# A change to a kernel

A Trainium2 kernel in raw Bass. Each change is traced through the code before it is run; then its result is given, and at the end why.

## The kernel

This version passes the check below. Parts that the changes do not touch are left out, as marked.

~~~python
from contextlib import ExitStack
import numpy as np
import concourse.bass as bass
from concourse import mybir
F32 = mybir.dt.float32
BF16 = mybir.dt.bfloat16
I32 = mybir.dt.int32
U32 = mybir.dt.uint32
U8 = mybir.dt.uint8
ALU = mybir.AluOpType
ACT = mybir.ActivationFunctionType
AX = mybir.AxisListType.X
ENG = mybir.EngineType
P = 128
N, D, H, L, FF = 3125, 128, 8, 2, 512
HD = D // H
E = 103125
BLOCKS = -(-N // P)
NP = BLOCKS * P
TAIL = N - (BLOCKS - 1) * P
TILES = -(-E // P)
G = 4
# ... lines 23 to 29 left out
MAIN = MAIN_GROUPS * G
TILES_P = SEAMS + MAIN
HOTS = 2 * SEAM_GROUPS + MAIN_GROUPS
ROW_END, ROW_BEGIN, ROW_MAIN = 0, 32, 32 + SEAMS
SC = -(-(ROW_MAIN + MAIN) // P)
TC = -(-TILES_P // P)
BODY = 4
BODIES = HOTS // BODY
FC = FF // P
# ... lines 39 to 42 left out
KV = 2 * D
AGG = D + H
# ... lines 45 to 48 left out
CHUNK_SIZES = (3, 3, 3, 3, 3, 3, 3, 2, 2)
CHUNKS = [(sum(CHUNK_SIZES[:c]), size) for c, size in enumerate(CHUNK_SIZES)]
NCH = len(CHUNKS)
CB = max(CHUNK_SIZES)
# ... lines 53 to 55 left out
READY = [ready(c) for c in range(NCH)]
BASE = [r + 1 for r in READY]
HT = 52
HSTEPS = -(-TILES // HT)
HP = HT // PAIR
HE = HSTEPS * HT
W_POS, W_QKV, W_O, W_1, W_2 = 0, D, 4 * D, 5 * D, 5 * D + FF
# ... lines 63 to 67 left out
W_ALL = V_ROWS + RC
PARTS = 3
# ... lines 70 to 81 stand in the diff
def gathers(n):
    return min(G, TILES - n % GROUPS * G)
# ... lines 84 to 102 left out
def blocks_by(c):
    return CHUNKS[c][0] + CHUNKS[c][1]
def turn_numbers():
    turns, used = {}, [0] * 8
    def use(phase, c, what, k):
        turns[phase, c, what] = (k, used[k])
# ... lines 109 to 118 stand in the diff
        use(0, c, "T", (3, 6, 7, 1)[c % 4])
        for k in ROWS_AFTER.get(c, ()):
            use(0, k, "rows", 4 + k % 2)
    for i in range(len(KV_PAIRS)):
# ... lines 123 to 128 stand in the diff
                a, b = (4, 6) if c == NCH - 1 else (3, 1) if c == NCH - 2 else (1, 3)
                at = s - BASE[c]
                if at == PE_OUT:
                    use(phase, c, "out", a)
                elif at == PE_O:
                    use(phase, c, "o", b)
# ... lines 135 to 150 left out
TURN = turn_numbers()
def build(nc, x_in, src_flat, src_tiles, dst_tiles, dst_last, weights, out):
    with ExitStack() as ctx:
        def sb(name, shape, dt=F32):
            return ctx.enter_context(nc.sbuf_tensor(name, shape, dt))
        def sem(name):
            return ctx.enter_context(nc.semaphore(name))
        bank = [ctx.enter_context(nc.psum_tensor(f"bank{i}", [P, 512], F32)) for i in range(8)]
        kv_table = [nc.dram_tensor(f"kv_table{l}", [NP, KV], F32, kind="Internal").ap() for l in range(L)]
# ... lines 160 to 163 left out
        ident = sb("ident", [P, P])
# ... lines 165 to 167 left out
        zeros = sb("zeros", [P, G * H])
# ... lines 169 to 179 left out
        xnT = sb("xnT", [P, 2, CB * P])
        qkv = sb("qkv", [P, 2, CB, 3 * D])
        hT = sb("hT", [P, FC, CB * P])
        qp = sb("qp", [P, BLOCKS, 3, D], BF16)
# ... lines 184 to 190 stand in the diff
        rstd = sb("rstd", [P, BLOCKS])
        shift = sb("shift", [P, BLOCKS])
        x_sums = sb("x_sums", [P, 2, BLOCKS])
        loop_att = sb("loop_att", [P, BLOCKS * H])
        loop_nan = sb("loop_nan", [P, BLOCKS * H], U8)
        rsum = sb("rsum", [P, BLOCKS, H])
        rel = sb("rel", [P, SC * P])
        srcidx = sb("srcidx", [P, SC * P], U32)
# ... lines 199 to 208 left out
        msg = sb("msg", [P, 2, G, AGG])
# ... lines 210 to 222 left out
        after = sb("after", [BLOCKS, 1])
        backward = sb("backward", [BLOCKS, BLOCKS])
        placed = sb("placed", [BLOCKS, BLOCKS])
# ... lines 226 to 240 left out
        deg = sb("deg", [P, 2, BLOCKS])
# ... lines 242 to 244 left out
        spare = onehot[:].rearrange("p o g c -> p (o g c)")
# ... lines 246 to 248 left out
        src_nat = qkv[:].rearrange("p u b c -> p (u b c)")[:, 0:HE].bitcast(I32)
        spare = agg[:].rearrange("p b c -> p (b c)")
        low_i = spare[:, 0:HE].bitcast(I32)
        high_i = spare[:, HE:2 * HE].bitcast(I32)
        xn_nat = spare[:, 0:NP].rearrange("p (b c) -> p b c", c=D)
# ... lines 254 to 260 stand in the diff
        spare = spare[:, 2 * HE:2 * HE + 8 * SC * P].bitcast(F32)
        step_dst, step_src = (spare[:, k * SC * P:(k + 1) * SC * P].bitcast(I32) for k in range(2))
        step_dst_f, step_src_f = (spare[:, k * SC * P:(k + 1) * SC * P] for k in (2, 3))
        spare = kvr[:].rearrange("p r g c -> p (r g c)")
        kv_nat = spare[:, G * KV:G * KV + BLOCKS * KV].rearrange("p (b c) -> p b c", c=KV)
        spare = spare.bitcast(BF16)
        digit = spare[:, 0:LO * HP].rearrange("p (n t) -> p n t", t=HP)
# ... lines 268 to 276 stand in the diff
        degT = xn[0:BLOCKS, 0, 0, :]
        q_nat = qkv[:].rearrange("p u b c -> p u (b c)")[:, :, 0:G * D].rearrange("p u (b c) -> p u b c", c=D)
# ... lines 279 to 298 left out
        s_degT_ps = sem("s_degT_ps")
        s_degT = sem("s_degT")
        s_degR_ps = sem("s_degR_ps")
        s_degR = sem("s_degR")
# ... lines 303 to 314 left out
        s_deg = sem("s_deg")
# ... lines 316 to 318 left out
        s_wdeg = sem("s_wdeg")
# ... lines 320 to 331 left out
        s_xn_nat = sem("s_xn_nat")
        s_first_table = sem("s_first_table")
# ... lines 334 to 340 stand in the diff
        s_full = [sem(f"s_full{k}") for k in range(8)]
        s_read = [sem(f"s_read{k}") for k in range(8)]
# ... lines 343 to 352 left out
        s_q1 = sem("s_q1")
        s_r1 = sem("s_r1")
        s_q2 = sem("s_q2")
        s_q3 = sem("s_q3")
        s_table = [sem(f"s_table{u}") for u in range(2)]
        s_loop_att = sem("s_loop_att")
        s_loop_ex = sem("s_loop_ex")
        s_agg0 = sem("s_agg0")
        s_out = sem("s_out")
        s_rel_bf = sem("s_rel_bf")
        s_rel_table = sem("s_rel_table")
# ... lines 364 to 378 left out
        def blocks_of(t, c):
            b0, nb = CHUNKS[c]
            return t[:, b0:b0 + nb, :]
# ... lines 382 to 385 left out
        def full(phase, c, what):
            k, before = TURN[phase, c, what]
            return s_full[k], before + 1
        def read(phase, c, what):
            k, before = TURN[phase, c, what]
            return s_read[k], before + 1
        def buffer(phase, c):
            return (phase * NCH + c) % 2
        def stored(phase, c):
            return 16 * sum(CHUNKS[k][1] for p in range(1, phase + 1) for k in range(NCH)
                            if buffer(p, k) == buffer(phase, c) and (p, k) <= (phase, c))
        def moved(c):
# ... lines 398 to 403 stand in the diff
            each = -(-sums(n) // 2)
            return bank[4 + 2 * (n % 2) + j // each][:, j % each * AGG:(j % each + 1) * AGG]
        ex = bank[0][:, G * H:2 * G * H]
        iota_ps = bank[0][:, P:2 * P]
        counts_ps = bank[2][:, 0:2 * HI]
        degT_ps = bank[2][0:BLOCKS, P:2 * P]
        degR_ps = bank[2][:, 2 * P:2 * P + BLOCKS]
# ... lines 411 to 413 left out
        def read_block_ranks(engine, b0, nb):
            return nc.values_load_multi_w_load_instructions(blockrank[0:1, b0:b0 + nb], engines=(engine,), min_val=0, max_val=BLOCKS - 1,
                                                            skip_runtime_bounds_check_because="how many blocks have fewer steps")[1]
# ... lines 417 to 421 left out
        def read_perm(engine, b0, nb, top=BLOCKS - 1):
            return nc.values_load_multi_w_load_instructions(permrow[0:1, b0:b0 + nb], engines=(engine,), min_val=0, max_val=top,
                                                            skip_runtime_bounds_check_because="the number of the block that has a rank")[1]
        program = ctx.enter_context(nc.Block())
        @program.sync
        def _(sp):
# ... lines 428 to 430 left out
            for k in range(X_LOADS):
                blocks = slice(k * X_BLOCKS, (k + 1) * X_BLOCKS)
# ... lines 433 to 449 left out
            def rel_rows(body):
# ... lines 451 to 454 left out
                if is_seam(group):
                    ends = row_of(group) - ROW_END
                    rows_of = rel_table[ROW_END:ROW_END + 2 * (ROW_BEGIN - ROW_END), :].rearrange("(a h s) e -> a h s e", a=1, h=2)
                    sp.dma_start(to.rearrange("p (h c) -> p h c", h=2),
                                 rows_of[:, :, ends:ends + 2 * G, :].rearrange("a h s e -> a h (s e)").broadcast_to([P, 2, 2 * G * P])).then_inc(s_relT[body % 2], 16)
                else:
                    sp.dma_start(to, rel_table[row_of(group):row_of(group) + BODY * G, :].rearrange("(a s) e -> a (s e)", a=1).broadcast_to([P, BODY * G * P])).then_inc(s_relT[body % 2], 16)
            rel_rows(0)
            rel_rows(1)
            table = kv_table[0].rearrange("(b p) c -> p b c", p=P)
            for i, (b0, nb) in enumerate(KV_PAIRS):
                sp.wait_ge(*read(0, i, "kv"))
                sp.dma_start(table[:, b0:b0 + nb, :], kv_nat[:, b0:b0 + nb, :]).then_inc(s_first_table, 16)
            for c, (b0, nb) in enumerate(NAT):
                ranks = read_block_ranks(ENG.SP, b0, nb)
# ... lines 470 to 482 stand in the diff
            def store_table(l, c):
                b0, nb = CHUNKS[c]
                blocks = read_perm(ENG.SP, b0, nb)
                sp.wait_ge(*read(l, c, last_p(c)))
                table = kv_table[l].rearrange("(b p) c -> p b c", p=P)
                for j, b in enumerate(blocks):
                    sp.dma_start(table[:, bass.ds(b, 1), :], qkv[:, buffer(l, c), j:j + 1, D:3 * D]).then_inc(s_table[buffer(l, c)], 16)
            def store_out(c):
                b0, nb = CHUNKS[c]
                ranks = read_perm(ENG.SP, b0, min(nb, RANKED - b0), RANKED - 1)
                sp.wait_ge(*read(L, c, "y"))
                by_block = out[0:RANKED * P, :].rearrange("(b p) c -> p b c", p=P)
                for j, b in enumerate(ranks):
                    sp.dma_start(by_block[:, bass.ds(b, 1), :], x[:, b0 + j:b0 + j + 1, :]).then_inc(s_out, 16)
                if blocks_by(c) == BLOCKS:
                    sp.dma_start(out[RANKED * P:N, :], x[0:TAIL, RANKED, :]).then_inc(s_out, 16)
            for l in range(L):
                for s in range(SLOTS):
# ... lines 501 to 511 stand in the diff
                            store_out(c)
            sp.wait_ge(s_out, 16 * BLOCKS)
        @program.gpsimd
        def _(pool):
# ... lines 516 to 571 left out
            for k in (2, 3):
                pool.wait_ge(*read(0, k, "rows"))
            for n in range(L * GROUPS):
# ... lines 575 to 577 left out
                elif g == 0:
                    for u in range(2):
                        c = NCH - 1 - u
# ... lines 581 to 588 stand in the diff
        @program.tensor
        def _(pe):
            def claim(phase, c, what):
                k, before = TURN[phase, c, what]
                if before:
                    pe.wait_ge(s_read[k], before)
            def use(phase, c, what):
                return bank[TURN[phase, c, what][0]]
# ... lines 597 to 608 left out
            def fold_bias():
                pe.wait_ge(s_const, CONSTS)
                claim(0, 0, "posT")
                for l in range(L):
                    pe.wait_ge(s_w[l], 16)
                    mm = pe.transpose(use(0, 0, "posT")[:, l * D:(l + 1) * D], w[l][:, W_POS:W_POS + D], ident[:])
                mm.then_inc(full(0, 0, "posT")[0], 1)
                pe.wait_ge(s_pos_bias, L)
                pe.wait_ge(s_wq, L)
                for l in range(L):
# ... lines 619 to 631 stand in the diff
                pe.transpose(use(0, 0, "biasT")[0:PARTS * L * RC, 0:D], bias_f[:], ident[:]).then_inc(full(0, 0, "biasT")[0], 1)
            def turn_ranks():
                pe.wait_ge(s_steprank, 1)
                claim(0, 0, "rankT")
                pe.transpose(use(0, 0, "rankT")[0:SC, 0:P], steprank[:], ident[:]).then_inc(full(0, 0, "rankT")[0], 1)
            def turn_rows(k):
                which, half = divmod(k, 2)
                rows_f = (step_dst_f, step_src_f)[which]
                pe.wait_ge(s_rows_f, 3)
                claim(0, k, "rows")
                for c in range(half * 4, min(SC, (half + 1) * 4)):
                    mm = pe.transpose(use(0, k, "rows")[:, c % 4 * P:(c % 4 + 1) * P], rows_f[:, c * P:(c + 1) * P], ident[:])
                mm.then_inc(full(0, k, "rows")[0], 1)
# ... lines 645 to 659 left out
            def queries(c):
# ... lines 661 to 666 left out
                mm.then_inc(full(0, c, "q")[0], 1)
            for k in range(HSTEPS):
                hist_step(k)
                if k == 1:
                    pe.wait_ge(s_sized, 1)
                    pe.matmul(bank[0][:, BLOCKS:3 * BLOCKS], ones[0:BLOCKS, :], larger[:].rearrange("c k b -> c (k b)"), start=True, stop=True).then_inc(s_begin_ps, 1)
                    pe.wait_ge(s_placed, 1)
# ... lines 674 to 683 stand in the diff
                    turn_nat(c)
                    for which in ROWS_AFTER.get(c, ()):
                        turn_rows(which)
# ... lines 687 to 694 stand in the diff
                mm = pe.matmul(deg_ps, halves[:, (1 - h) * LO:(3 - h) * LO], counts[:, h::2], start=h == 0, stop=h == 1)
            mm.then_inc(s_deg_ps, 1)
            keys_values(1)
            pe.wait_ge(s_degsum, 1)
# ... lines 699 to 710 stand in the diff
                elif which == "ln2":
                    pe.wait_ge(s_xn2, (phase - 1) * BLOCKS + blocks_by(c))
                else:
                    pe.wait_ge(s_xn1, (phase - 1) * BLOCKS + blocks_by(c))
                claim(phase, c, which)
                for j in range(CHUNKS[c][1]):
                    mm = pe.transpose(bank_cols(phase, c, which)[:, j * P:(j + 1) * P], xn[:, buffer(phase, c), j, :], ident[:])
                mm.then_inc(full(phase, c, which)[0], 1)
            def project(phase, c, j):
                pe.wait_ge(*read(phase, c, "ln1"))
# ... lines 721 to 815 left out
        def _(act):
# ... lines 817 to 824 left out
            for b in range(BLOCKS):
                if b % X_BLOCKS == 0:
                    act.wait_ge(s_x[b // X_BLOCKS], 16)
                act.activation(x_nat[:, b, :], x_raw[:, b, :], ACT.Identity, accum_out=x_sums[:, 0, b:b + 1]).then_inc(s_sums_in, 1)
            act.wait_ge(s_mean_in, 1)
            for b in range(BLOCKS):
                act.activation(x_nat[:, b, :], x_raw[:, b, :], ACT.Square, bias=shift[:, b:b + 1], accum_out=x_sums[:, 1, b:b + 1]).then_inc(s_sums_in, 1)
            root_var(s_var_in, 1, mv[:, :, 1], std[:], s_std)
            act.wait_ge(s_shift, 1)
            for b in range(BLOCKS):
# ... lines 835 to 843 stand in the diff
                act.activation(xn_nat[:, b, :], x_nat[:, b, :], ACT.Square, accum_out=x_sums[:, 1, b:b + 1]).then_inc(s_squares, 1)
            root_var(s_var0, 1, mv[:, :, 1], std[:], s_std)
            act.wait_ge(s_shift, 2)
            act.wait_ge(s_squares, BLOCKS)
            for b in range(BLOCKS):
# ... lines 849 to 863 stand in the diff
            act.activation(degstd[:], degsum_ps, ACT.Sqrt, scale=1.0 / (N - 1)).then_inc(s_degstd, 1)
            def q_first_nat(c):
                b0, nb = NAT[c]
                act.wait_ge(*read(0, c, "q"))
                if c >= 2:
                    act.wait_ge(s_qp[c % 2], moved(c - 2))
                act.copy(q_parts[:, c % 2, 0:nb, 0, :], q_nat[:, c % 2, 0:nb, :]).then_inc(s_q1, 1)
            def q_second_nat(c):
# ... lines 872 to 881 stand in the diff
                s_done = read(phase, c, which)[0]
                if which == "out":
                    act.copy(target, bank_cols(phase, c, which)).then_inc(s_done, 1)
                elif which == "ln2":
                    wl = w[phase - 1]
                    act.activation(target, bank_cols(phase, c, which), ACT.Identity, bias=wl[:, V_B2:V_B2 + 1], scale=wl[:, V_G2:V_G2 + 1]).then_inc(s_done, 1)
                else:
                    wl = w[phase]
                    act.activation(target, bank_cols(phase, c, which), ACT.Identity, bias=wl[:, V_B1:V_B1 + 1], scale=wl[:, V_G1:V_G1 + 1]).then_inc(s_done, 1)
            def q_first(phase, c):
                act.wait_ge(*read(phase, c, last_p(c)))
                act.copy(blocks_of(qp[:, :, 0, :], c), qkv[:, buffer(phase, c), 0:CHUNKS[c][1], 0:D]).then_inc(s_q1, 1)
            def q_second(phase, c):
                act.wait_ge(s_r1, turn_no(phase, c))
# ... lines 896 to 902 stand in the diff
                act.wait_ge(*full(phase, c, f"f{f}"))
                if f == 0 and c:
                    act.wait_ge(*full(phase, c - 1, "y"))
                elif f == 0 and phase > 1:
                    act.wait_ge(*full(phase - 1, NCH - 1, "y"))
                act.activation(hT[:, f, 0:nb * P], bank_cols(phase, c, f"f{f}"), ACT.Gelu, bias=w[l][:, V_FF + f:V_FF + f + 1]).then_inc(read(phase, c, f"f{f}")[0], 1)
# ... lines 909 to 914 stand in the diff
                        root_var(s_var2, (phase - 1) * BLOCKS + by, mv[:, b0:by, 1], std[:, b0:by], s_std2)
                    elif at == ACT_LN2:
# ... lines 917 to 934 left out
            def edge_spread(n):
                for h, m in enumerate(hots(n)):
# ... lines 937 to 941 left out
                    act.activation(apart[:], relT[:, m // BODY % 2, r, :], ACT.Abs, bias=minus_p[:]).then_inc(s_apart, 1)
# ... lines 943 to 946 left out
            def edge_exp(n):
                act.wait_ge(s_attc, n + 1)
                act.activation(ex, attc[:, n % 2, :], ACT.Exp).then_inc(s_ex, 1)
                if n >= 2:
                    act.wait_ge(s_agg_ps, n - 1)
# ... lines 952 to 962 stand in the diff
                    if s < GROUPS:
                        edge_exp(n)
# ... lines 965 to 968 left out
        def _(dve):
# ... lines 970 to 1015 left out
            def place_steps():
# ... lines 1017 to 1045 left out
                dve.tensor_scalar(block128[:], stepblock[:], float(P), None, ALU.mult).then_inc(s_block128, 1)
            def scale_queries():
                for l in range(L):
                    dve.wait_ge(s_w[l], 16)
                    dve.tensor_tensor(pos_bias[:, l:l + 1], w[l][:, V_POS:V_POS + 1], w[l][:, V_DEG:V_DEG + 1], ALU.add).then_inc(s_pos_bias, 1)
                    dve.tensor_scalar(w[l][:, W_QKV:W_QKV + D], w[l][:, W_QKV:W_QKV + D], HD ** -0.5, None, ALU.mult).then_inc(s_wq, 1)
                    link(dve.tensor_copy(bias_col[:, l, :], w[l][:, V_ROWS:V_ROWS + RC]))
                    link(dve.tensor_scalar(bias_col[:, l, R_QKV:R_QKV + 1], bias_col[:, l, R_QKV:R_QKV + 1], HD ** -0.5, None, ALU.mult))
            def position_bias():
# ... lines 1055 to 1064 stand in the diff
            link(dve.tensor_tensor(below, last_f[:].unsqueeze(1).broadcast_to([P, BLOCKS - 1, TC]), thr[:].unsqueeze(2).broadcast_to([P, BLOCKS - 1, TC]), ALU.is_lt))
            dve.tensor_reduce(count[:], below, AX, ALU.add).then_inc(s_count, 1)
            dve.wait_ge(s_src, 16)
# ... lines 1068 to 1071 left out
            for k in range(HSTEPS):
# ... lines 1073 to 1082 left out
                elif k == 5:
                    position_bias()
                    dve.wait_ge(*full(0, 0, "rankT"))
# ... lines 1086 to 1092 stand in the diff
            dve.tensor_copy(counts[LO:2 * LO, :], counts_ps[LO:2 * LO, HI:2 * HI]).then_inc(s_counts, 1)
            dve.wait_ge(s_deg_ps, 1)
            dve.scalar_tensor_tensor(out=deg[:, 0, :], in0=deg_ps, scalar=1.0 - (E + N) / N, in1=valid[:], op0=ALU.add, op1=ALU.mult).then_inc(s_deg_in, 1)
            dve.wait_ge(s_degstd, 1)
            link(dve.tensor_scalar(degstd[:], degstd[:], 1e-6, None, ALU.add))
            link(dve.reciprocal(degstd[:], degstd[:]))
# ... lines 1099 to 1112 stand in the diff
            def norm_stats(c, s_var):
                b0, nb = CHUNKS[c]
# ... lines 1115 to 1120 left out
            def normalise(phase, c, s_root, s_inverse, s_done):
# ... lines 1122 to 1126 left out
                for j in range(nb):
                    b = b0 + j
                    dve.tensor_scalar(xn[:, buffer(phase, c), j, :], x[:, b, :], mv[:, b, 0:1], rstd[:, b:b + 1], ALU.subtract, ALU.mult).then_inc(s_done, 1)
                dve.wait_ge(s_done, (phase - 1) * BLOCKS + b0 + nb)
            def attention_norm(phase, c):
                b0, nb = CHUNKS[c]
# ... lines 1133 to 1138 stand in the diff
                dve.wait_ge(s_rsum, m)
                dve.tensor_tensor(by_head(xn[:, buffer(phase, c), 0:nb, :]), by_head(blocks_of(agg[:, :, 0:D], c)),
                                  rsum[:, b0:b0 + nb, :].unsqueeze(3).broadcast_to([P, nb, H, HD]), ALU.mult).then_inc(s_norm, 1)
            def add_to_x(phase, c, which):
                dve.wait_ge(*full(phase, c, which))
                dve.tensor_tensor(blocks_of(x, c), blocks_of(x, c), bank_blocks(phase, c, which), ALU.add).then_inc(read(phase, c, which)[0], 1)
                dve.wait_ge(*read(phase, c, which))
            def add_x0(c):
                dve.tensor_tensor(blocks_of(x, c), blocks_of(x, c), blocks_of(x0, c), ALU.add).then_inc(s_x0_added, 1)
                dve.wait_ge(s_x0_added, c + 1)
            def qkv_out(phase, c, j):
                k = TURN[phase, c, f"p{j}"][0]
# ... lines 1151 to 1158 stand in the diff
            def q_rest(phase, c):
                nb, u = CHUNKS[c][1], buffer(phase, c)
                dve.wait_ge(s_q1, turn_no(phase, c))
                dve.wait_ge(s_q3, turn_no(phase, c) - 2)
                dve.tensor_tensor(qres[:, u, 0:nb, :], qkv[:, u, 0:nb, 0:D], blocks_of(qp[:, :, 0, :], c), ALU.subtract).then_inc(s_r1, 1)
            def q_third(phase, c):
# ... lines 1165 to 1190 stand in the diff
                        add_to_x(phase, c, "o")
                        norm_stats(c, s_var2)
# ... lines 1193 to 1216 left out
            def edge_onehot(n):
                for h, m in enumerate(hots(n)):
                    row = row_of(n, at_begin=h == 1)
                    if m >= OH:
                        dve.wait_ge(s_agg_ps, group_of(m - OH) + 1)
                    dve.tensor_tensor(onehot[:, m % OH, :, :], iota_ps.unsqueeze(1).broadcast_to([P, G, P]),
                                      rel[:, row:row + G].unsqueeze(2).broadcast_to([P, G, P]), ALU.is_equal).then_inc(s_oh, 1)
# ... lines 1224 to 1247 left out
            def edge_iteration(n):
                g = n % GROUPS
                ranks = read_ranks(ENG.DVE, n - 2) if g >= 2 else None
                def add(j):
# ... lines 1252 to 1261 left out
                add(3)
                if g >= 2 and is_seam(n - 2):
                    add(G)
                if n + 2 < L * GROUPS:
                    edge_onehot(n + 2)
# ... lines 1267 to 1276 stand in the diff
                dve.wait_ge(*full(0, c, "q"))
                if c >= 2:
                    dve.wait_ge(s_q1, c - 1)
                for j in range(nb):
                    ins = dve.scalar_tensor_tensor(out=q_nat[:, c % 2, j, :], in0=u_deg[:, 0, 0:D], scalar=deg[:, 0, b0 + j:b0 + j + 1], in1=bank[k][:, j * D:(j + 1) * D], op0=ALU.mult, op1=ALU.add)
                ins.then_inc(s_read[k], 1)
                dve.wait_ge(*read(0, c, "q"))
            def q_rest_nat(c):
                b0, nb = NAT[c]
                dve.wait_ge(s_q1, c + 1)
                dve.wait_ge(s_q3, c)
                dve.tensor_tensor(qres_nat[:, 0:nb, :], q_nat[:, c % 2, 0:nb, :], q_parts[:, c % 2, 0:nb, 0, :], ALU.subtract).then_inc(s_r1, 1)
            def q_third_nat(c):
# ... lines 1290 to 1319 stand in the diff
                        edge_iteration(n)
                    elif s == GROUPS:
                        edge_msg(n - 1)
                        for k in (n - 2, n - 1):
                            ranks = read_ranks(ENG.DVE, k)
                            for j in range(sums(k)):
# ... lines 1326 to 1332 stand in the diff
OUT_SHAPE = (N, D)
def kernel(**inputs):
# ... lines 1335 to 1361 left out
~~~

## The check

Each version is built for the chip and then run in the instruction-level simulator with its race detector on. The run must end, and the outputs must be finite and agree with the reference within bounds. A version can fail by a data race, a semaphore race, a deadlock, NaN or inf, wrong values, a read of memory that it has not written, or a refusal by the build. The simulator fills memory that was never written with NaN and refuses most reads of bytes that still belong to an earlier tile.

## Change 1, to the kernel above

~~~diff
--- before.py
+++ after.py
@@ -70,12 +70,13 @@
 X_LOADS, X_BLOCKS = 5, 5
 NAT = [(b, min(4, BLOCKS - b)) for b in range(0, BLOCKS, 4)]
 NATS = len(NAT)
-ROWS_AFTER = {1: (0,), 3: (1,), 5: (2,), 6: (3,)}
+ROWS_AFTER = {5: (2,), 6: (3,)}
 KV_PAIRS = [(b, min(2, BLOCKS - b)) for b in range(0, BLOCKS, 2)]
 DVE_NORM, DVE_O, DVE_LN2, DVE_Y, DVE_LN1, DVE_QKV, DVE_SCORES, DVE_Q2, DVE_LOOP, DVE_Q3 = 0, 2, 4, 9, 11, 13, 15, 16, 17, 18
 PE_OUT, PE_O, PE_LN2, PE_FF, PE_Y, PE_LN1, PE_QKV = 1, 2, 5, 6, 8, 12, 13
 ACT_OUT, ACT_STD2, ACT_LN2, ACT_FF, ACT_STD1, ACT_LN1, ACT_Q1, ACT_LOOP, ACT_Q2 = 1, 3, 5, 6, 10, 12, 15, 16, 17
 SP_OUT, SP_TABLE = 10, 15
+SP_LOOP1, DVE_LOOP1_Q, DVE_LOOP1_SCORES, ACT_LOOP1, DVE_LOOP1 = -7, -4, -3, -3, -2
 SLOTS = BASE[-1] + DVE_Q3 + 1
 def step_of(n):
     return n // GROUPS, n % GROUPS
@@ -109,10 +110,8 @@
         used[k] += 1
     use(0, 0, "posT", 1)
     use(0, 0, "bias", 4)
-    for l in range(L):
-        use(0, l, "u", 3 + 2 * l)
-    for l in range(L):
-        use(0, l, "fold", 7 - l)
+    use(0, 0, "u", 3)
+    use(0, 0, "fold", 7)
     use(0, 0, "biasT", 4)
     use(0, 0, "rankT", 1)
     for c in range(NATS):
@@ -123,6 +122,10 @@
         use(0, i, "kv", (3, 1, 4, 5, 6, 7)[i % 6])
     for c in range(NATS):
         use(0, c, "q", (1, 4, 5, 6, 7, 3)[c % 6])
+    for k in range(2):
+        use(0, k, "rows", 4 + k)
+    use(0, 1, "u", 6)
+    use(0, 1, "fold", 7)
     for phase in range(1, L + 1):
         for s in range(SLOTS):
             for c in range(NCH):
@@ -184,7 +187,7 @@
         qres = sb("qres", [P, 2, CB, D])
         agg = sb("agg", [P, BLOCKS, AGG])
         loops = sb("loops", [P, BLOCKS, AGG])
-        loops_nat = sb("loops_nat", [P, BLOCKS, AGG])
+        x_nat = sb("x_nat", [P, BLOCKS, D])
         stats = sb("stats", [P, BLOCKS, 6])
         mv = sb("mv", [P, BLOCKS, 2])
         std = sb("std", [P, BLOCKS])
@@ -254,7 +257,7 @@
         spare = loops[:].rearrange("p b c -> p (b c)")
         xnT_nat = spare[:, 0:NP]
         x_raw = spare[:, 0:NP].rearrange("p (b c) -> p b c", c=D)
-        x0 = x_nat = loops_nat[:].rearrange("p b c -> p (b c)")[:, 0:NP].rearrange("p (b c) -> p b c", c=D)
+        x0 = x_nat
         spare = qp[:].rearrange("p b k c -> p (b k c)")
         low = spare[:, 0:HE]
         high = spare[:, HE:2 * HE]
@@ -268,9 +271,10 @@
         oh_high = spare[:, LO * HT:(LO + 2 * HI) * HT].rearrange("p (u i n t) -> p u i n t", u=2, i=PAIR, t=HP)
         oh_low = spare[:, (LO + 2 * HI) * HT:(3 * LO + 2 * HI) * HT].rearrange("p (u i n t) -> p u i n t", u=2, i=PAIR, t=HP)
         rel_bf = prod[:].rearrange("p j d -> p (j d)")[:, 0:SC * P // 2].bitcast(BF16)
-        spare = hT[:].rearrange("p f c -> p (f c)")
+        spare = xnT[:].rearrange("p u c -> p (u c)")
         wposT = spare[:, 0:L * D].rearrange("p (l c) -> p l c", l=L)
         wdeg_wide = spare[:, L * D:2 * L * D].rearrange("p (l c) -> p l c", l=L)
+        spare = hT[:].rearrange("p f c -> p (f c)")
         counts = spare[:, 4 * D:4 * D + HI]
         halves = spare[:, 5 * D:5 * D + 3 * LO]
         q_parts = hT[:].rearrange("p f c -> p (f c)").bitcast(BF16).rearrange("p (u b k c) -> p u b k c", u=2, k=3, c=D)
@@ -334,7 +338,12 @@
         s_zero = sem("s_zero")
         s_qp = [sem(f"s_qp{u}") for u in range(2)]
         s_x_ranked = sem("s_x_ranked")
-        s_loops_ranked = sem("s_loops_ranked")
+        s_loop1_kv = sem("s_loop1_kv")
+        s_loop1_sum = sem("s_loop1_sum")
+        s_loop1_q = sem("s_loop1_q")
+        s_loop1_att = sem("s_loop1_att")
+        s_loop1_ex = sem("s_loop1_ex")
+        s_loop1 = sem("s_loop1")
         s_x0 = sem("s_x0")
         s_looped = sem("s_looped")
         s_x0_added = sem("s_x0_added")
@@ -398,6 +407,8 @@
             return 16 * sum(NAT[k][1] for k in range(c % 2, c + 1, 2))
         def turn_no(phase, c):
             return NATS + (phase - 1) * NCH + c + 1
+        def loop_no(phase, c):
+            return (phase - 1) * NCH + c + 1
         def last_p(c):
             return f"p{CHUNKS[c][1] - 1}"
         def sum_ps(n, j):
@@ -470,13 +481,19 @@
                 sp.wait_ge(s_q3, c + 1)
                 for j, r in enumerate(ranks):
                     sp.dma_start(qp[:, bass.ds(r, 1), :, :], q_parts[:, c % 2, j:j + 1, :, :]).then_inc(s_qp[c % 2], 16)
-            def rank_loops():
-                sp.wait_ge(s_agg0, NATS)
-                for b0, nb in NAT:
-                    for j, r in enumerate(read_block_ranks(ENG.SP, b0, nb)):
-                        sp.dma_start(loops[:, bass.ds(r, 1), :], loops_nat[:, b0 + j:b0 + j + 1, :]).then_inc(s_loops_ranked, 16)
+            def load_loops(c):
+                b0, nb = CHUNKS[c]
+                blocks = read_perm(ENG.SP, b0, nb)
+                if c >= 2:
+                    sp.wait_ge(s_table[buffer(1, c)], stored(1, c - 2))
+                    sp.wait_ge(s_agg0, loop_no(1, c - 2))
+                    sp.wait_ge(s_r1, turn_no(1, c - 2))
+                    sp.wait_ge(s_q1, turn_no(1, c - 2))
+                table = kv_table[0].rearrange("(b p) c -> p b c", p=P)
+                for j, b in enumerate(blocks):
+                    sp.dma_start(qkv[:, buffer(1, c), j:j + 1, D:3 * D], table[:, bass.ds(b, 1), :]).then_inc(s_loop1_kv, 16)
             def load_x0():
-                sp.wait_ge(s_loops_ranked, 16 * BLOCKS)
+                sp.wait_ge(s_x_ranked, 16 * BLOCKS)
                 for b0, nb in NAT:
                     for j, r in enumerate(read_block_ranks(ENG.SP, b0, nb)):
                         sp.dma_start(x0[:, bass.ds(r, 1), :], by_block[:, b0 + j:b0 + j + 1, :]).then_inc(s_x0, 16)
@@ -501,11 +518,11 @@
                     for body in range(2, L * BODIES):
                         if s < GROUPS and group_of((body - 1) * BODY - 1) - 1 == l * GROUPS + s:
                             rel_rows(body)
-                    if (l, s) == (0, BODY):
-                        rank_loops()
-                    elif (l, s) == (0, 2 * BODY):
+                    if (l, s) == (0, 2 * BODY):
                         load_x0()
                     for c in range(NCH):
+                        if l == 0 and s - BASE[c] == SP_LOOP1:
+                            load_loops(c)
                         if l + 1 < L and s - BASE[c] == SP_TABLE:
                             store_table(l + 1, c)
                         if l + 1 == L and s - BASE[c] == SP_OUT:
@@ -581,8 +598,6 @@
                         pool.wait_ge(s_table[buffer(l, c)], stored(l, c))
                 if n >= RING:
                     pool.wait_ge(s_msg, n - RING + 1)
-                elif 1 <= n <= NATS:
-                    pool.wait_ge(s_agg0, n)
                 for j in range(gathers(n)):
                     step = row_of(n, at_begin=True) + j
                     pool.indirect_dma_start(kvr[:, n % RING, j, :], None, kv_table[l], bass.IndirectOffsetOnAxis(ap=srcidx[:, step:step + 1], axis=0)).then_inc(s_kv[n % RING], 16)
@@ -619,13 +634,14 @@
                     for r in range(3):
                         mm = pe.matmul(use(0, 0, "bias")[:, 3 * l + r:3 * l + r + 1], w[l][:, W_QKV + r * D:W_QKV + (r + 1) * D], pos_bias[:, l:l + 1], start=True, stop=True)
                 mm.then_inc(full(0, 0, "bias")[0], 1)
-                for l in range(L):
-                    pe.wait_ge(s_wdeg, l + 1)
-                    pe.matmul(use(0, l, "u")[:, 0:3 * D], wdeg_wide[:, l, :], w[l][:, W_QKV:W_QKV + 3 * D], start=True, stop=True).then_inc(full(0, l, "u")[0], 1)
-            def fold_positions():
+            def fold_degree(l):
+                pe.wait_ge(s_wdeg, l + 1)
+                claim(0, l, "u")
+                pe.matmul(use(0, l, "u")[:, 0:3 * D], wdeg_wide[:, l, :], w[l][:, W_QKV:W_QKV + 3 * D], start=True, stop=True).then_inc(full(0, l, "u")[0], 1)
+            def fold_positions(l):
                 pe.wait_ge(*read(0, 0, "posT"))
-                for l in range(L):
-                    pe.matmul(use(0, l, "fold")[:, 0:3 * D], wposT[:, l, :], w[l][:, W_QKV:W_QKV + 3 * D], start=True, stop=True).then_inc(full(0, l, "fold")[0], 1)
+                claim(0, l, "fold")
+                pe.matmul(use(0, l, "fold")[:, 0:3 * D], wposT[:, l, :], w[l][:, W_QKV:W_QKV + 3 * D], start=True, stop=True).then_inc(full(0, l, "fold")[0], 1)
             def turn_bias():
                 pe.wait_ge(s_split, 2 * PARTS)
                 claim(0, 0, "biasT")
@@ -674,10 +690,11 @@
                     pe.matmul(perm_ps, blockno, placed[:], start=True, stop=True).then_inc(s_perm_ps, 1)
                 elif k == 3:
                     fold_bias()
+                    fold_degree(0)
                 elif k == 4:
                     turn_ranks()
                 elif k == 6:
-                    fold_positions()
+                    fold_positions(0)
                 elif k == 9:
                     turn_bias()
                 for c in {10: (0,), 11: (1,), 12: (2, 3), 13: (4, 5), 14: (6,)}.get(k, ()):
@@ -687,8 +704,7 @@
             for c in range(NATS):
                 pe.wait_ge(*read(0, c, "T"))
             pe.wait_ge(s_bias3, 16 * PARTS)
-            for l in range(L):
-                pe.wait_ge(*read(0, l, "fold"))
+            pe.wait_ge(*read(0, 0, "fold"))
             keys_values(0)
             pe.wait_ge(s_counts, 1)
             for h in range(2):
@@ -699,12 +715,19 @@
             pe.matmul(degsum_ps, ones[:], degsum[:], start=True, stop=True).then_inc(s_degsum_ps, 1)
             for i in range(2, len(KV_PAIRS)):
                 keys_values(i)
+                if i == 6:
+                    pe.wait_ge(s_deg, 1)
+                    pe.transpose(degT_ps, deg[:, 0, :], ident[:]).then_inc(s_degT_ps, 1)
+                elif i == 8:
+                    pe.wait_ge(s_degT, 1)
+                    pe.matmul(degR_ps, degT, placed[:], start=True, stop=True).then_inc(s_degR_ps, 1)
             for c in range(NATS):
                 queries(c)
-            pe.wait_ge(s_deg, 1)
-            pe.transpose(degT_ps, deg[:, 0, :], ident[:]).then_inc(s_degT_ps, 1)
-            pe.wait_ge(s_degT, 1)
-            pe.matmul(degR_ps, degT, placed[:], start=True, stop=True).then_inc(s_degR_ps, 1)
+            for k in range(2):
+                turn_rows(k)
+            for l in range(1, L):
+                fold_degree(l)
+                fold_positions(l)
             def turn(phase, c, which):
                 if which == "out":
                     pe.wait_ge(s_norm, (phase - 1) * NCH + c + 1)
@@ -835,9 +858,10 @@
                 act.activation(x_nat[:, b, :], x_raw[:, b, :], ACT.Relu, bias=shift[:, b:b + 1], scale=rstd[:, b:b + 1], accum_out=x_sums[:, 0, b:b + 1]).then_inc(s_relu, 1)
             act.wait_ge(*full(0, 0, "posT"))
             act.copy(wposT, bank[TURN[0, 0, "posT"][0]][:, 0:L * D].rearrange("p (l c) -> p l c", l=L)).then_inc(read(0, 0, "posT")[0], 1)
-            for l in range(L):
+            def degree_rows(l):
                 act.wait_ge(*full(0, l, "u"))
                 act.copy(u_deg[:, l, :], bank[TURN[0, l, "u"][0]][:, 0:3 * D]).then_inc(read(0, l, "u")[0], 1)
+            degree_rows(0)
             act.wait_ge(s_relu, BLOCKS)
             act.wait_ge(s_digits, 2)
             for b in range(BLOCKS):
@@ -849,15 +873,17 @@
                 act.activation(xn_nat[:, b, :], x_nat[:, b, :], ACT.Identity, bias=shift[:, b:b + 1], scale=rstd[:, b:b + 1]).then_inc(s_xn_nat, 1)
             act.wait_ge(*full(0, 0, "biasT"))
             act.copy(bias_parts[:], bank[TURN[0, 0, "biasT"][0]][0:PARTS * L * RC, 0:D]).then_inc(read(0, 0, "biasT")[0], 1)
+            def rows_out(k):
+                act.wait_ge(*full(0, k, "rows"))
+                cols = slice(k % 2 * 4 * P, min(SC, (k % 2 + 1) * 4) * P)
+                act.copy((rel, srcidx)[k // 2][:, cols], bank[TURN[0, k, "rows"][0]][:, 0:cols.stop - cols.start]).then_inc(read(0, k, "rows")[0], 1)
             for c in range(NATS):
                 cols = slice(NAT[c][0] * P, (NAT[c][0] + NAT[c][1]) * P)
                 act.wait_ge(*full(0, c, "T"))
                 act.activation(xnT_nat[:, cols], bank[TURN[0, c, "T"][0]][:, 0:cols.stop - cols.start], ACT.Identity,
                                bias=w[0][:, V_B1:V_B1 + 1], scale=w[0][:, V_G1:V_G1 + 1]).then_inc(read(0, c, "T")[0], 1)
                 for k in ROWS_AFTER.get(c, ()):
-                    act.wait_ge(*full(0, k, "rows"))
-                    cols = slice(k % 2 * 4 * P, min(SC, (k % 2 + 1) * 4) * P)
-                    act.copy((rel, srcidx)[k // 2][:, cols], bank[TURN[0, k, "rows"][0]][:, 0:cols.stop - cols.start]).then_inc(read(0, k, "rows")[0], 1)
+                    rows_out(k)
             act.wait_ge(s_deg_in, 1)
             act.activation(degsq[:], deg[:, 0, :], ACT.Square, accum_out=degsum[:]).then_inc(s_degsum, 1)
             act.wait_ge(s_degsum_ps, 1)
@@ -872,10 +898,10 @@
                 b0, nb = NAT[c]
                 act.wait_ge(s_r1, c + 1)
                 act.copy(q_parts[:, c % 2, 0:nb, 1, :], qres_nat[:, 0:nb, :]).then_inc(s_q2, 1)
-            def loop_exp_nat(c):
-                b0, nb = NAT[c]
-                act.wait_ge(s_loop_att, c + 1)
-                act.activation(loops_nat[:, b0:b0 + nb, D:AGG], loop_att[:, b0 * H:(b0 + nb) * H].rearrange("p (b h) -> p b h", h=H), ACT.Exp).then_inc(s_loop_ex, 1)
+            def loop1_exp(c):
+                b0, nb = CHUNKS[c]
+                act.wait_ge(s_loop1_att, c + 1)
+                act.activation(loops[:, b0:b0 + nb, D:AGG], loop_att[:, b0 * H:(b0 + nb) * H].rearrange("p (b h) -> p b h", h=H), ACT.Exp).then_inc(s_loop1_ex, 1)
             def untranspose(phase, c, which):
                 act.wait_ge(*full(phase, c, which))
                 target = xnT[:, buffer(phase, c), 0:CHUNKS[c][1] * P]
@@ -896,7 +922,7 @@
                 act.copy(blocks_of(qp[:, :, 1, :], c), qres[:, buffer(phase, c), 0:CHUNKS[c][1], :]).then_inc(s_q2, 1)
             def loop_exp(phase, c):
                 b0, nb = CHUNKS[c]
-                act.wait_ge(s_loop_att, turn_no(phase, c))
+                act.wait_ge(s_loop_att, loop_no(phase, c))
                 act.activation(agg[:, b0:b0 + nb, D:AGG], loop_att[:, b0 * H:(b0 + nb) * H].rearrange("p (b h) -> p b h", h=H), ACT.Exp).then_inc(s_loop_ex, 1)
             def gelu(phase, c, f):
                 l, nb = phase - 1, CHUNKS[c][1]
@@ -909,6 +935,8 @@
             def dense_parts(phase, s):
                 for c in range(NCH):
                     at, b0, by = s - BASE[c], CHUNKS[c][0], blocks_by(c)
+                    if phase == 1 and at == ACT_LOOP1:
+                        loop1_exp(c)
                     if at == ACT_OUT:
                         untranspose(phase, c, "out")
                     elif at == ACT_STD2:
@@ -952,11 +980,13 @@
                 act.activation(msg[:, n % 2, :, D:AGG], attc[:, n % 2, :].rearrange("p (j h) -> p j h", h=H), ACT.Exp).then_inc(s_den, 1)
             edge_spread(0)
             edge_spread(1)
-            act.wait_ge(s_x_ranked, 16 * BLOCKS)
             for c in range(NATS):
                 q_first_nat(c)
-                loop_exp_nat(c)
                 q_second_nat(c)
+            for k in range(2):
+                rows_out(k)
+            for l in range(1, L):
+                degree_rows(l)
             for l in range(L):
                 for s in range(SLOTS):
                     n = l * GROUPS + s
@@ -1055,10 +1085,9 @@
                 dve.wait_ge(*full(0, 0, "bias"))
                 added = bank[TURN[0, 0, "bias"][0]][:, 0:L * 3].rearrange("p (l c) -> p l c", l=L)
                 dve.tensor_tensor(bias_col[:, :, R_QKV:R_QKV + 3], bias_col[:, :, R_QKV:R_QKV + 3], added, ALU.add).then_inc(read(0, 0, "bias")[0], 1)
-            def fold_positions():
-                for l in range(L):
-                    dve.wait_ge(*full(0, l, "fold"))
-                    dve.tensor_tensor(w[l][:, W_QKV:W_QKV + 3 * D], w[l][:, W_QKV:W_QKV + 3 * D], bank[TURN[0, l, "fold"][0]][:, 0:3 * D], ALU.add).then_inc(read(0, l, "fold")[0], 1)
+            def fold_positions(l):
+                dve.wait_ge(*full(0, l, "fold"))
+                dve.tensor_tensor(w[l][:, W_QKV:W_QKV + 3 * D], w[l][:, W_QKV:W_QKV + 3 * D], bank[TURN[0, l, "fold"][0]][:, 0:3 * D], ALU.add).then_inc(read(0, l, "fold")[0], 1)
             dve.wait_ge(s_last, 16)
             link(dve.tensor_copy(last_f[:], last_i[:]))
             dve.wait_ge(s_const, COUNT_CONSTS)
@@ -1086,7 +1115,7 @@
                     dve.tensor_copy(rankT[:], bank[TURN[0, 0, "rankT"][0]][0:SC, 0:P]).then_inc(read(0, 0, "rankT")[0], 1)
                 elif k == 8:
                     first_layer_var()
-                    fold_positions()
+                    fold_positions(0)
                     scale_and_shift(1)
             dve.wait_ge(s_hist_mm, HSTEPS)
             dve.tensor_copy(counts[0:LO, :], counts_ps[0:LO, 0:HI])
@@ -1099,14 +1128,19 @@
             dve.wait_ge(s_deg_in, 1)
             dve.tensor_scalar(deg[:, 0, :], deg[:, 0, :], degstd[:], None, ALU.mult).then_inc(s_deg, 1)
             dve.wait_ge(s_deg, 1)
-            for l in range(L):
-                dve.wait_ge(*read(0, l, "u"))
+            dve.wait_ge(*read(0, 0, "u"))
             for i, (b0, nb) in enumerate(KV_PAIRS):
                 k = TURN[0, i, "kv"][0]
                 dve.wait_ge(*full(0, i, "kv"))
                 for j in range(nb):
                     ins = dve.scalar_tensor_tensor(out=kv_nat[:, b0 + j, :], in0=u_deg[:, 0, D:3 * D], scalar=deg[:, 0, b0 + j:b0 + j + 1], in1=bank[k][:, j * KV:(j + 1) * KV], op0=ALU.mult, op1=ALU.add)
                 ins.then_inc(s_read[k], 1)
+                if i == 2:
+                    dve.wait_ge(s_degT_ps, 1)
+                    dve.tensor_copy(degT, degT_ps).then_inc(s_degT, 1)
+                elif i == 4:
+                    dve.wait_ge(s_degR_ps, 1)
+                    dve.tensor_copy(deg[:, 1, :], degR_ps).then_inc(s_degR, 1)
             def by_head(t):
                 return t.rearrange("p b (h d) -> p b h d", d=HD)
             stats_done = [0]
@@ -1133,6 +1167,7 @@
                 l, m = phase - 1, (phase - 1) * NCH + c + 1
                 dve.wait_ge(s_agg, sums_by(l * GROUPS + READY[c]))
                 if l == 0:
+                    dve.wait_ge(s_loop1, c + 1)
                     dve.tensor_tensor(blocks_of(agg, c), blocks_of(agg, c), blocks_of(loops, c), ALU.add).then_inc(s_looped, 1)
                     dve.wait_ge(s_looped, c + 1)
                 dve.reciprocal(rsum[:, b0:b0 + nb, :], agg[:, b0:b0 + nb, D:AGG]).then_inc(s_rsum, 1)
@@ -1151,8 +1186,10 @@
                 dve.wait_ge(*full(phase, c, f"p{j}"))
                 if j == 0:
                     dve.wait_ge(s_q1, turn_no(phase, c) - 2)
-                    dve.wait_ge(s_agg0, turn_no(phase, c) - 2)
+                    if phase == 1:
+                        dve.wait_ge(s_loop1, c + 1)
                     if c >= 2:
+                        dve.wait_ge(s_agg0, loop_no(phase, c - 2))
                         dve.wait_ge(s_table[buffer(phase, c)], stored(phase, c - 2))
                 r = CHUNKS[c][0] + j
                 dve.scalar_tensor_tensor(out=qkv[:, buffer(phase, c), j, :], in0=u_deg[:, phase, :], scalar=deg[:, 1, r:r + 1], in1=bank[k][:, 0:3 * D], op0=ALU.mult, op1=ALU.add).then_inc(s_read[k], 1)
@@ -1165,26 +1202,55 @@
                 nb, u = CHUNKS[c][1], buffer(phase, c)
                 dve.wait_ge(s_q2, turn_no(phase, c))
                 dve.tensor_tensor(blocks_of(qp[:, :, 2, :], c), qres[:, u, 0:nb, :], blocks_of(qp[:, :, 1, :], c), ALU.subtract).then_inc(s_q3, 1)
-            def self_scores(q, k, b0, nb):
+            def self_scores(q, k, b0, nb, s_done):
                 cols = slice(b0 * H, (b0 + nb) * H)
                 link(dve.tensor_tensor(prod[:, 0:nb, :], q, k, ALU.mult))
                 link(dve.tensor_reduce(loop_att[:, cols], prod[:, 0:nb, :].rearrange("p b (h d) -> p (b h) d", d=HD), AX, ALU.add))
                 link(dve.tensor_tensor(loop_nan[:, cols], loop_att[:, cols], loop_att[:, cols], ALU.not_equal))
                 link(dve.tensor_scalar(loop_att[:, cols], loop_att[:, cols], -50.0, 50.0, ALU.max, ALU.min))
-                dve.copy_predicated(loop_att[:, cols], loop_nan[:, cols], zeros[:, 0:nb * H]).then_inc(s_loop_att, 1)
+                dve.copy_predicated(loop_att[:, cols], loop_nan[:, cols], zeros[:, 0:nb * H]).then_inc(s_done, 1)
             def loop_scores(phase, c):
                 b0, nb = CHUNKS[c]
                 u = buffer(phase, c)
                 dve.wait_ge(*read(phase, c, last_p(c)))
-                self_scores(qkv[:, u, 0:nb, 0:D], qkv[:, u, 0:nb, D:2 * D], b0, nb)
+                self_scores(qkv[:, u, 0:nb, 0:D], qkv[:, u, 0:nb, D:2 * D], b0, nb, s_loop_att)
             def loop_values(phase, c):
                 b0, nb = CHUNKS[c]
-                dve.wait_ge(s_loop_ex, turn_no(phase, c))
+                dve.wait_ge(s_loop_ex, loop_no(phase, c))
                 dve.tensor_tensor(by_head(agg[:, b0:b0 + nb, 0:D]), by_head(qkv[:, buffer(phase, c), 0:nb, 2 * D:3 * D]),
                                   agg[:, b0:b0 + nb, D:AGG].unsqueeze(3).broadcast_to([P, nb, H, HD]), ALU.mult).then_inc(s_agg0, 1)
+            def loop1_queries(c):
+                nb, u = CHUNKS[c][1], buffer(1, c)
+                for k in range(2):
+                    dve.wait_ge(s_qp[k], moved(NATS - 1 - (NATS - 1 - k) % 2))
+                if c >= 2:
+                    dve.wait_ge(s_q1, turn_no(1, c - 2))
+                    dve.wait_ge(s_r1, turn_no(1, c - 2))
+                q = qkv[:, u, 0:nb, 0:D]
+                dve.tensor_tensor(q, blocks_of(qp[:, :, 2, :], c), blocks_of(qp[:, :, 1, :], c), ALU.add).then_inc(s_loop1_sum, 1)
+                dve.wait_ge(s_loop1_sum, c + 1)
+                dve.tensor_tensor(q, q, blocks_of(qp[:, :, 0, :], c), ALU.add).then_inc(s_loop1_q, 1)
+            def loop1_scores(c):
+                b0, nb = CHUNKS[c]
+                u = buffer(1, c)
+                dve.wait_ge(s_loop1_q, c + 1)
+                dve.wait_ge(s_loop1_kv, 16 * blocks_by(c))
+                self_scores(qkv[:, u, 0:nb, 0:D], qkv[:, u, 0:nb, D:2 * D], b0, nb, s_loop1_att)
+            def loop1_values(c):
+                b0, nb = CHUNKS[c]
+                dve.wait_ge(s_loop1_ex, c + 1)
+                dve.tensor_tensor(by_head(loops[:, b0:b0 + nb, 0:D]), by_head(qkv[:, buffer(1, c), 0:nb, 2 * D:3 * D]),
+                                  loops[:, b0:b0 + nb, D:AGG].unsqueeze(3).broadcast_to([P, nb, H, HD]), ALU.mult).then_inc(s_loop1, 1)
             def dense_parts(phase, s):
                 for c in range(NCH):
                     at, nb = s - BASE[c], CHUNKS[c][1]
+                    if phase == 1:
+                        if at == DVE_LOOP1_Q:
+                            loop1_queries(c)
+                        elif at == DVE_LOOP1_SCORES:
+                            loop1_scores(c)
+                        elif at == DVE_LOOP1:
+                            loop1_values(c)
                     if at == DVE_NORM:
                         attention_norm(phase, c)
                     elif at == DVE_O:
@@ -1267,10 +1333,6 @@
                 edge_guard(n)
             dve.tensor_copy(iota_ps, iota_free[:]).then_inc(s_iota_ps, 1)
             dve.wait_ge(s_iota_ps, 1)
-            for k in range(2):
-                dve.wait_ge(*read(0, k, "rows"))
-            edge_onehot(0)
-            edge_onehot(1)
             def queries_nat(c):
                 b0, nb = NAT[c]
                 k = TURN[0, c, "q"][0]
@@ -1290,30 +1352,25 @@
                 b0, nb = NAT[c]
                 dve.wait_ge(s_q2, c + 1)
                 dve.tensor_tensor(q_parts[:, c % 2, 0:nb, 2, :], qres_nat[:, 0:nb, :], q_parts[:, c % 2, 0:nb, 1, :], ALU.subtract).then_inc(s_q3, 1)
-            def loop_values_nat(c):
-                b0, nb = NAT[c]
-                dve.wait_ge(s_loop_ex, c + 1)
-                dve.tensor_tensor(by_head(loops_nat[:, b0:b0 + nb, 0:D]), by_head(kv_nat[:, b0:b0 + nb, D:KV]),
-                                  loops_nat[:, b0:b0 + nb, D:AGG].unsqueeze(3).broadcast_to([P, nb, H, HD]), ALU.mult).then_inc(s_agg0, 1)
-            dve.wait_ge(s_rel_table, 16)
             for c in range(NATS + 1):
                 if c < NATS:
-                    b0, nb = NAT[c]
                     queries_nat(c)
-                    self_scores(q_nat[:, c % 2, 0:nb, :], kv_nat[:, b0:b0 + nb, 0:D], b0, nb)
                 if c >= 1:
-                    loop_values_nat(c - 1)
                     q_third_nat(c - 1)
                 if c < NATS:
                     q_rest_nat(c)
-            dve.wait_ge(s_degT_ps, 1)
-            dve.tensor_copy(degT, degT_ps).then_inc(s_degT, 1)
-            dve.wait_ge(s_degR_ps, 1)
-            dve.tensor_copy(deg[:, 1, :], degR_ps).then_inc(s_degR, 1)
+            for k in range(2):
+                dve.wait_ge(*read(0, k, "rows"))
+            edge_onehot(0)
+            edge_onehot(1)
+            for l in range(1, L):
+                fold_positions(l)
+                dve.wait_ge(*read(0, l, "u"))
+            dve.wait_ge(s_rel_table, 16)
             dve.wait_ge(s_zero, 1)
             for l in range(L):
                 if l:
-                    dve.wait_ge(s_agg0, NATS + l * NCH)
+                    dve.wait_ge(s_agg0, l * NCH)
                 for s in range(SLOTS):
                     n = l * GROUPS + s
                     if s < GROUPS:
@@ -1326,7 +1383,6 @@
                                 edge_add(k, j, ranks)
                     if (l, s) == (0, BASE[0]):
                         dve.wait_ge(s_x_ranked, 16 * BLOCKS)
-                        dve.wait_ge(s_loops_ranked, 16 * BLOCKS)
                     elif (l, s) == (L - 1, BASE[0]):
                         dve.wait_ge(s_x0, 16 * BLOCKS)
                     dense_parts(l + 1, s)
~~~

### Trace

1. Hunks in order.
- Constants: ROWS_AFTER loses rows 0 and 1; SP_LOOP1, DVE_LOOP1_* and ACT_LOOP1 slots are added.
- Turn table: "u" 0 (bank 3) and "fold" 0 (bank 7) stay early. After the "q" turns come "rows" 0 and 1 (banks 4, 5), "u" 1 (bank 6) and "fold" 1 (bank 7).
- SBUF: loops_nat (BLOCKS*AGG) becomes x_nat (BLOCKS*D); wposT and wdeg_wide move from hT to xnT.
- Semaphores: s_loops_ranked goes, six s_loop1* arrive, and loop_no is added.
- SP: rank_loops goes, load_loops(c) reads kv_table[0] into qkv, load_x0 waits on s_x_ranked. Pool drops its s_agg0 wait.
- PE: fold_degree(l) and fold_positions(l) are split; degT/degR move among the kv pairs; rows 0, 1 and the layer 1 folds follow the queries.
- ACT: degree_rows and rows_out are split; rows_out(0), rows_out(1) and degree_rows(1) follow the q loop; loop1_exp is added.
- DVE: degT/degR copies sit at kv pairs 2 and 4; loop1_* parts are added; edge_onehot(0) and edge_onehot(1) come after the q loop; s_agg0 counts are renumbered.

2. Size of the new xnT views. xnT holds 2*CB*P = 2*3*128 = 768 floats. wposT takes 0..255 and wdeg_wide 256..511, so both fit. Hazard: PE reads wdeg_wide for layer 1 late, and ACT's untranspose(1,0,"out") overwrites xnT. That ACT instruction waits full(1,0,"out"), incremented by a PE transpose issued after fold_positions(1). MATMULs complete in program order on TensorE, as the Trainium skill's TensorE page states, so the read is finished.

3. Why they moved: q_parts spans 2*4*3*128 = 3072 bf16 = 1536 floats, all of hT (4*384 = 1536). With layer 1's fold now after queries, wposT could not remain there. The same question applies to every other operand whose read has moved past the queries, notably turn_rows(0) and turn_rows(1).

4. degT and degR. DVE handles pairs 0, 1, 2, then waits s_degT_ps. PE sends that after keys_values(6), on bank 3, which was pair 0's bank and has been read. Pair 7 takes bank 1 (pair 1 read) and pair 8 bank 4 (pair 2 read), then PE waits s_degT, which DVE has issued. DVE waits s_degR_ps after pair 4, already queued by PE. No cycle. Both PSUM results are in bank 2, no kv bank.

5. Operand of the moved turn_rows. The lines are `rows_f = (step_dst_f, step_src_f)[which]`, `pe.wait_ge(s_rows_f, 3)` and `pe.transpose(..., rows_f[:, c * P:(c + 1) * P], ident[:])`. For k = 0 and 1, which = 0, so step_dst_f is read: k = 0 columns 0..511, k = 1 from 512.

6. Where step_dst_f lives. The view lines run consecutively across the hunk: `spare = qp[:].rearrange("p b k c -> p (b k c)")`, low, high, then `spare = spare[:, 2 * HE:2 * HE + 8 * SC * P].bitcast(F32)`, and step_dst_f is slice k = 2 of it. It is therefore inside qp. TILES = ceil(103125/128) = 806, HSTEPS = 16, HE = 832, 2*HE = 1664 bf16. SC's inputs are partly left out; about 840 rows gives SC = 7. Slice 2 starts at bf16 element 1664 + 2*2*896 = 5248 and ends at 7040. One block of qp is 3*128 = 384 elements, so the slice covers parts of ranks 13 to 18. Another SC near this value still keeps the slice inside qp's 9600 elements.

7. Who overwrites qp. SP runs, for c over NATS, `sp.wait_ge(s_q3, c + 1)` and then `sp.dma_start(qp[:, bass.ds(r, 1), :, :], q_parts[...])`. The ranks r over all seven c are the block ranks 0..24, so 13..18 are always written by some c. The only printed wait in that loop is s_q3; the text from `ranks =` to the DMA is contiguous, with nothing hidden.

8. Can s_q3 imply that PE has read the rows? First trips: DVE does queries_nat(0), q_rest_nat(0), queries_nat(1), q_third_nat(0); s_q3 = 1 and SP may write c = 0. PE claims bank 4 for rows 0 after q turn 1 is read, which is about the same moment. Rows 1 claims bank 5 and needs q turn 2 read, in DVE's c = 2 trip, after q_third_nat(0). So SP's c = 0 write can precede PE's read. Middle, c = 3: s_q3 = 4 comes from q_third_nat(3), with inputs from full "q", s_q1 and s_q2 and nothing from rows. Last, c = 6: q_third_nat(6) needs s_q2 = 7, which ACT raises in its q loop; ACT's rows_out(0) and DVE's read(0,k,"rows") waits both come after their q loops. No edge from turn_rows to any of the seven groups.

9. Could SP's earlier waits supply the edge? It waited read(0,i,"kv") for every pair. Before the change, turn_rows(0) and turn_rows(1) ran beside the T turns, ahead of keys_values on PE, so a kv read proved them complete. Now they are behind the queries, so those waits say nothing. Claims order PE after DVE, the opposite direction from what is needed. Rows 2 and 3 remain at T 5 and 6 and stay covered. The overlap is real: DMA write against PE read of step_dst_f.

10. Might it deadlock first? ACT's q loop needs s_qp from SP for c >= 2, and SP first runs rel_rows(0), dependent on rel_table. rel_bf's producer is left out; if it used rel, a cycle would arise, but the table's layout (step by edge) matches step_dst_f untransposed. Nothing printed shows a cycle.

11. Remaining places. load_loops(0) reads kv_table[0] after SP's s_x_ranked wait or earlier; its completion wait on s_first_table is not visible on SP, though omitted lines hold the other uses. qkv_out waits s_loop1 c+1 before overwriting loop1 operands. loop1_queries waits both s_qp at full counts before reading qp. s_agg0 is consistently renumbered through loop_no.

12. Ranking. The missing edge between PE's transposes of step_dst_f and SP's qp DMAs exists on every schedule and is met in the prologue, before layer work. Corrupted rel values would be a consequence; the detector should report the unordered pair first. Forecast: data race.

Verdict before the run: it fails with a data race (chance of passing: 5 in 100).

### Result

The version failed with a data race.

~~~text
RaceCondition: Single-core race (core 0)
READ(qp) without proper synchronization with prior op WRITE(qp) that updates s_qp0 to 16, but this READ only waited on s_qp0 >= 0. The prior op is SDMA packets on HWDGE queue of SP (qSPDynamicHW) engines 0,1,2,3,4,5,6,7,8,9,10,11,12,13,14,15 (#54 on engine 0).
Prior Instruction I-349 :  SP DMACopy out=[dt.bfloat16@qp_set:R[SP_tmp_347][[9600, 128], [1, 384]]] in=[dt.bfloat16@hT_set:[[3072, 128], [1, 384]]] queue=qSPDynamicHW mode=Copy oob_is_err=True cce_op=AluOpType.bypass single_packet=False ant_dge_precooked=False  update:S[s_qp0]+=16
Current Instruction I-7608 :  PE Matmult out=[dt.float32@bank5_set+128:[[512, 128], [1, 128]]] in=[dt.float32@ident_set:[[128, 128], [1, 128]], dt.float32@qp_set+3264:[[4800, 128], [1, 128]]] start_tensor_calc=True stop_tensor_calc=True is_transpose=True tile_size=(128, 128) tile_position=(0, 0) 
~~~

## Trying a fix

Step 8 found this. I-7608, the PE transpose into bank5 at column 128, is `turn_rows(1)` reading `step_dst_f` in qp; I-349 is an SP rank write counted on s_qp0. SP must wait for PE's `full`, since ACT's `read` comes only after its q loop needs `s_qp`.

~~~diff
--- before.py
+++ after.py
@@ -480,4 +480,7 @@
                 ranks = read_block_ranks(ENG.SP, b0, nb)
                 sp.wait_ge(s_q3, c + 1)
+                if c == 0:
+                    for k in range(2):
+                        sp.wait_ge(*full(0, k, "rows"))
                 for j, r in enumerate(ranks):
                     sp.dma_start(qp[:, bass.ds(r, 1), :, :], q_parts[:, c % 2, j:j + 1, :, :]).then_inc(s_qp[c % 2], 16)
~~~

Every qp write now follows both row transposes. No cycle shows: PE needs q turns 1 and 2 read, which DVE reaches with `s_q1` and `s_q2` of the first chunks, before ACT first needs `s_qp` at c = 2. The left-out waits in `queries` are likely harmless. A second fault may be hidden in the layer 1 loop parts, for instance the SP read of `kv_table[0]`, likely ordered by `rel_rows`. Chance of passing: 77 in 100.

The patched version passed the check.

The patched version passes in the simulator and was not run on a chip. The patch cures the fault: SP's first rank DMA into qp now follows PE's transposes for rows 0 and 1. It gives up that overlap. The wait for k = 0 adds nothing, since PE runs the two in order. The try's remarks on `queries` and `rel_rows` rested on left-out lines. No other place to mend shows.

## Why change 1 failed

The rule, from the code and the message, is that a DMA write that one engine issues and another engine's read of the same bytes must be ordered by a wait, or by a chain of waits, between them. Before the change, SP's waits on `read(0, i, "kv")` supplied it. On a chip rows 1 must wait for q turn 2's read, while SP's first group may go earlier, so wrong destination rows are likely (not run).

The trace in hindsight. The forecast was right, and by the true cause. Steps 5 to 9 decided it: the moved read, its address in qp, and SP's lone `s_q3` wait. Step 6's "about 840 rows gives SC = 7" rested on left-out lines; offset 3264 in the message, which is 832 + 2*7*128 + 5*128, confirms SC = 7. Step 10 guessed about `rel_bf`, and step 11 left the `s_first_table` wait open. The patched version keeps both arrangements and passes, so the check finds neither a deadlock nor a race there.

To carry over. When a transpose or matmul is moved later on its queue, find the buffer that its operand view aliases. Check that each later writer of those bytes waits, directly or through a chain, for the read itself or for a matmul, transpose or drain that now follows it on that queue, since waits on work formerly issued behind it no longer cover it.
